# A change to a kernel

A Trainium2 kernel in raw Bass. Each change is traced through the code before it is run; then its result is given, and at the end why.

## The inputs

From the reference program:

~~~python
kernel_name = 'mk_gnn_preln_d4_gnn_r8_49b0ad'
~~~

The reference program's inputs, by name, type and shape:

~~~text
x: float32 [6250, 128]
src: int32 [206250]
dst: int32 [206250]
edge_attr_3: float32 [206250, 3]
edge_weight: float32 [206250]
L0_gnn_W: float32 [128, 128]
L0_gnn_attn_l: float32 [4, 32]
L0_gnn_attn_r: float32 [4, 32]
L0_gnn_bias: float32 [128]
L0_gnn_Wo: float32 [128, 128]
L0_gnn_bo: float32 [128]
L0_gnn_gamma: float32 [128]
L0_gnn_beta: float32 [128]
L1_gnn_weight: float32 [128, 128]
L1_gnn_lin1_w: float32 [128, 128]
L1_gnn_lin1_b: float32 [128]
L1_gnn_lin2_w: float32 [128, 128]
L1_gnn_lin2_b: float32 [128]
L2_gnn_W_up0: float32 [32, 32]
L2_gnn_W_up1: float32 [32, 32]
L2_gnn_mlp_w0: float32 [8, 64]
L2_gnn_mlp_b0: float32 [64]
L2_gnn_mlp_w1: float32 [64, 64]
L2_gnn_mlp_b1: float32 [64]
L2_gnn_mlp_w2: float32 [64, 128]
L2_gnn_mlp_b2: float32 [128]
L2_gnn_W_out0: float32 [64, 32]
L2_gnn_W_out1: float32 [64, 32]
L3_gnn_W: float32 [128, 128]
L3_gnn_bias: float32 [128]
L3_gnn_ln_gamma: float32 [128]
L3_gnn_ln_beta: float32 [128]
~~~

## The kernel

This version passes the check below. Parts that the changes do not touch are left out, as marked.

~~~python
import concourse.bass as bass
from concourse import mybir
from contextlib import ExitStack
import numpy as np
F32, BF16, I32 = mybir.dt.float32, mybir.dt.bfloat16, mybir.dt.int32
ALU = mybir.AluOpType
ACT = mybir.ActivationFunctionType
AX = mybir.AxisListType.X
P = 128
N = 6250
E = 206250
C = 128
H, F = 4, 32
# ... lines 14 to 19 left out
B0 = 16
# ... lines 21 to 25 left out
W0 = 2 * H + C
W1 = C + 1
COPIES = 2 * U
BIG = 1e30
EPS = 1e-5
CI, CJ, CT, CH, CM, CP, CR, CO, CEND = 0, 128, 256, 384, 512, 528, 529, 530, 658
# ... lines 32 to 34 left out
def constants():
# ... lines 36 to 39 left out
    rows = np.arange(H * B0)
    k[:H * B0, CH:CM] = (rows[:, None] // B0) == (np.arange(P)[None, :] // F)
    k[:H * B0, CM:CP] = (rows[:, None] % B0) == np.arange(B0)[None, :]
    k[:, CP] = TN * P + np.arange(P)
# ... lines 44 to 46 left out
class Chain:
    def __init__(self, eng, sem):
        self.eng, self.sem, self.done, self.step, self.per = eng, sem, 0, None, 0
    def loop(self, step, per):
        self.step, self.per, self.n = step, per, 0
    def end(self, times):
        assert self.n == self.per, (self.n, self.per)
        self.done += times * self.per
        self.step = None
    def __call__(self, ins):
        ins.then_inc(self.sem, 1)
        if self.step is None:
            self.done += 1
            self.eng.wait_ge(self.sem, self.done)
        else:
            self.n += 1
            self.eng.wait_ge(self.sem, self.step * self.per + (self.done + self.n))
# ... lines 64 to 82 left out
def build(nc, a, out):
# ... lines 84 to 96 left out
    with ctx:
# ... lines 98 to 104 left out
        def alloc(stack):
            def sb(name, shape, dt=F32):
                return stack.enter_context(nc.sbuf_tensor(name, shape, dt))
            def ps(name, shape, dt=F32):
                return stack.enter_context(nc.psum_tensor(name, shape, dt))
# ... lines 110 to 114 left out
            return sb, ps, sem
# ... lines 116 to 120 left out
        K = sb("K", [P, CEND])
# ... lines 122 to 128 left out
        ident = K[:, CI:CJ]
        lane = K[:, CJ:CT]
        def nodes(table, width):
            return table[0:TN * P, :].rearrange("(t p) c -> p t c", p=P)[:, :, 0:width]
        def one_hots(dst, n):
            return nc.vector.tensor_tensor(
                dst, lane.unsqueeze(1).to_broadcast([P, dst.shape[1], P]),
                REL[:, bass.ds(n * dst.shape[1], dst.shape[1])].unsqueeze(2).to_broadcast([P, dst.shape[1], P]),
                ALU.is_equal)
# ... lines 138 to 144 left out
        with ExitStack() as st:
            sb, ps, sem = alloc(st)
# ... lines 147 to 156 left out
            with nc.Block() as block:
                @block.sync
                def _(sp):
                    sp.dma_start(K[:, :], a["consts"]).then_inc(s_in, 16)
# ... lines 161 to 175 left out
                def _(act):
                    lengths = a["weight_rows"].rearrange("t e -> (t e)").rearrange("(q k) -> q k", q=RQ)
                    groups = basis.rearrange("(q f g) h i e -> q f g h i e", q=RQ, f=2)
                    for half in range(2):
# ... lines 180 to 186 left out
                        nc.scalar.activation(radius, radius, ACT.Square, bias=K[0:NB * RQ, CR:CR + 1],
# ... lines 188 to 215 left out
        def node_stage(L, width, table, load, n_load, prepare, ones=0, extra=None, scale=None, clear=False):
            with ExitStack() as st:
                sb, ps, sem = alloc(st)
# ... lines 219 to 227 left out
                psT = ps(f"psT{L}", [P, 8, C])
                psM = ps(f"psM{L}", [P, 8, 2 * C])
# ... lines 230 to 233 left out
                with nc.Block() as block:
# ... lines 235 to 267 left out
                                nc.vector.tensor_copy(extra[:, at, 0:C], psM[:, 0:TG, C:2 * C])
                                nc.vector.tensor_copy(extra[:, at, C:2 * C], psT[:, 0:TG, :])
                            if scale is None:
                                nc.vector.tensor_copy(TAB[:, at, 0:width], psM[:, 0:TG, 0:width]).then_inc(s_done, 1)
                            else:
                                nc.vector.tensor_tensor(TAB[:, at, 0:width], psM[:, 0:TG, 0:width],
                                                        scale[:, at].unsqueeze(2).to_broadcast([P, TG, width]), ALU.mult).then_inc(s_done, 1)
                        with dve.Fori(0, steps - 1) as g:
                            dve.wait_ge(s_t, g + 1)
                            nc.vector.tensor_scalar(turn[:, :, :], hn[:, bass.ds((g + 1) * TG, TG), :], 0.0, None, ALU.max).then_inc(s_rows, 1)
                            dve.wait_ge(s_prod, g + 1)
                            store(bass.ds(g * TG, TG))
                        dve.wait_ge(s_prod, steps)
                        store(slice((steps - 1) * TG, TN))
                    @block.scalar
                    def _(act):
                        act.wait_ge(s_var, 1)
                        nc.scalar.activation(var[:, :], var[:, :], ACT.Sqrt).then_inc(s_sqrt, 1)
                        with act.Fori(0, steps) as g:
                            act.wait_ge(s_t, g + 1)
                            nc.scalar.copy(turned[:, :, :], psT[:, 0:TG, :]).then_inc(s_ht, 1)
                    @block.tensor
                    def _(pe):
                        with pe.Fori(0, steps) as g:
                            pe.wait_ge(s_rows, g + 1)
                            for i in range(TG):
                                last = nc.tensor.transpose(psT[:, i, :], turn[:, i, :], ident)
                            last.then_inc(s_t, 1)
                            pe.wait_ge(s_ht, g + 1)
                            for i in range(TG):
                                if extra is None:
                                    last = nc.tensor.matmul(psM[:, i, 0:width], turned[:, i, :], WT[:, :], start=True, stop=True)
                                else:
                                    nc.tensor.matmul(psM[:, i, 0:C], turned[:, i, :], WT[:, :], start=True, stop=True)
                                    nc.tensor.matmul(psM[:, i, C:2 * C], turned[:, i, :], WX[:, 0:C], start=True, stop=True)
                                    last = nc.tensor.matmul(psT[:, i, :], turned[:, i, :], WX[:, C:2 * C], start=True, stop=True)
                            last.then_inc(s_prod, 1)
                            pe.wait_ge(s_done, g + 1)
        def load0(sp, WT, WX, s_w):
            sp.dma_start(WT[:, 0:C], a["L0_gnn_W"]).then_inc(s_w, 16)
            for i, name in enumerate(("L0_gnn_attn_l", "L0_gnn_attn_r")):
                row = a[name].rearrange("h f -> (h f)").unsqueeze(0)
                sp.dma_start(WX[:, i * C:(i + 1) * C], row.to_broadcast([P, C])).then_inc(s_w, 16)
        def prepare0(link, WT, WX):
            for i in range(2):
                part = WX[:, i * C:(i + 1) * C]
                link(nc.vector.tensor_tensor(part, WT[:, 0:C], part, ALU.mult))
                link(nc.vector.reduce_sum(WT[:, C + i * H:C + (i + 1) * H], part.rearrange("p (h f) -> p h f", h=H), axis=AX))
        node_stage(0, W0, table0, load0, 3, prepare0)
        with ExitStack() as st:
            sb, ps, sem = alloc(st)
            R0 = H * B0
            CNT = HN[0:1, :]
            R = 4
            last = BATCHES - 1
            index = sb("index0", [P, R, B0], I32)
            rows = sb("rows0", [P, R, B0, W0])
            er = sb("er0", [P, R, B0, H])
            hot = sb("hot0", [P, 2, B0, P])
            hotT = sb("hotT0", [P, 2, 4, P])
            drow = sb("drow0", [R0, R, P])
            cut = sb("cut0", [R0, P + 1])
            score = sb("score0", [P, H, B0])
            scoreR = sb("scoreR0", [R0, P])
            low = sb("low0", [R0, P])
            top = sb("top0", [R0, P])
            shifted = sb("shifted0", [R0, P + 1])
            carryC = sb("carryC0", [R0, 1])
            tail = sb("tail0", [1, R0])
            run = sb("run0", [1, H, B0 + 1])
            carry = sb("carry0", [1, H, B0])
            prob = sb("prob0", [P, 2, B0, H, F])
            fadeL = sb("fadeL0", [R0, P])
            fade = sb("fade0", [P, 2, B0])
            sameR = sb("sameR", [1, T], BF16)
            sameC = sb("sameC", [1, T], BF16)
            lasts = rows[0:1, :, :, :].rearrange("o s t c -> o (s t c)").bitcast(I32)[:, 0:T]
            first_f = hot[0:1, 0, :, :].rearrange("o t e -> o (t e)")[:, 0:T]
            last_f = hot[0:1, 1, :, :].rearrange("o t e -> o (t e)")[:, 0:T]
            zero = sb("zero", [P, W1])
# ... lines 348 to 354 stand in the diff
                     "s_carry", "s_carryC", "s_shift", "s_exp", "s_probR", "s_fadeL", "s_fade", "s_msg", "s_sum", "s_free",
                     "s_batch", "s_chain", "s_out")
            s_count, s_prob, s_zero, s_clear = (sem(n + "_e0") for n in ("s_count", "s_prob", "s_zero", "s_clear"))
            (s_last, s_ready, s_hot, s_turn, s_hotT, s_er, s_score, s_scoreR, s_low, s_tail, s_carry, s_carryC, s_shift,
             s_exp, s_probR, s_fadeL, s_fade, s_msg, s_sum, s_free, s_batch, s_chain, s_out) = (sem(n + "_e0") for n in names)
            s_rows = gathered0
            s_index, s_erw, s_drow = (sem(n, R) for n in ("s_index_e0", "s_erw_e0", "s_drow_e0"))
            with nc.Block() as block:
                @block.sync
                def _(sp):
                    sp.dma_start(lasts, a["dst_last"]).then_inc(s_last, 16)
                    def load(n, g, r):
                        sp.wait_ge(s_batch, n + 1)
                        sp.dma_start(index[:, r, :], a["src_batches"][bass.ds(n, 1), :, :].rearrange("b p t -> (b p) t")).then_inc(s_index[r], 16)
                        for h in range(H):
                            sp.dma_start(drow[h * B0:(h + 1) * B0, r, :], dst_f[bass.ds(n * B0, B0), :]).then_inc(s_drow[r], 16)
                        for k in range(B0):
                            if k % U == 0:
                                firsts = windows(sp, n * B0 + k)
                            sp.dma_start(er[:, r, k, :], table0[bass.ds(firsts[k % U], P), C + H:C + 2 * H]).then_inc(s_erw[r], 16)
                    ring(sp, BATCHES, R, load)
                    for r in range(R):
                        sp.wait_ge(s_index[r], 16 * uses(BATCHES, R, r))
                        sp.wait_ge(s_drow[r], 16 * H * uses(BATCHES, R, r))
                        sp.wait_ge(s_erw[r], 16 * B0 * uses(BATCHES, R, r))
                    sp.wait_ge(s_batch, R + BATCHES)
                    sp.dma_start(count_d.unsqueeze(0), CNT[:, :]).then_inc(s_out, 16)
                    sp.wait_ge(s_out, 16)
                @block.gpsimd
                def _(pool):
                    def gather(n, g, r):
                        pool.wait_ge(s_index[r], 16 * g + 16)
                        pool.nop(nofuse=True)
                        for k in range(B0):
                            nc.gpsimd.indirect_dma_start(
                                out=rows[:, r, k, :], out_offset=None, in_=table0[:, :],
                                in_offset=bass.IndirectOffsetOnAxis(ap=index[:, r, k:k + 1], axis=0)).then_inc(s_rows[r], 16)
                    ring(pool, BATCHES, R, gather)
                    for r in range(R):
                        pool.wait_ge(s_rows[r], 16 * B0 * uses(BATCHES, R, r))
                @block.scalar
                def _(act):
                    act.wait_ge(s_zero, 1)
                    for k in range(COPIES):
                        act.dma_start(sums1[k].rearrange("(t p) c -> p t c", p=P), zero[:, :].unsqueeze(1).to_broadcast([P, NPAD // P, W1])).then_inc(s_clear, 16)
                    def step(n, g, r):
                        for q in range(B0 // 4):
                            act.wait_ge(s_turn, n * (B0 // 4) + (q + 1))
                            nc.scalar.copy(hotT[:, q % 2, :, :], psH[:, q % 2, :, :]).then_inc(s_hotT, 1)
                        act.wait_ge(s_shift, n + 1)
                        nc.scalar.activation(shifted[:, :], shifted[:, :], ACT.Exp).then_inc(s_exp, 1)
                        act.wait_ge(s_probR, n + 1)
                        act.wait_ge(s_batch, n + (R - 1))
                        nc.scalar.copy(prob[:, r % 2, :, :, :], psB[:, 128:128 + R0].rearrange("p (h t) -> p t h", h=H).unsqueeze(3).to_broadcast([P, B0, H, F])).then_inc(s_prob, 1)
                    ring(act, BATCHES, R, step)
                    act.wait_ge(s_clear, 16 * COPIES)
                @block.vector
                def _(dve):
                    link = Chain(dve, s_chain)
                    dve.wait_ge(s_last, 16)
                    link(nc.vector.memset(ACC[:, :, :], 0.0))
                    nc.vector.memset(CNT[:, :], 0.0)
                    nc.vector.memset(one_col[:, :], 1.0)
                    nc.vector.memset(zero[:, :], 0.0).then_inc(s_zero, 1)
                    nc.vector.memset(cut[:, :], 0.0)
                    link(nc.vector.memset(run[:, :, :], -BIG))
                    nc.vector.tensor_copy(first_f, D0[:, :])
                    link(nc.vector.tensor_copy(last_f, lasts))
                    link(nc.vector.memset(sameR[:, :], 1.0))
                    link(nc.vector.memset(sameC[:, :], 1.0))
                    link(nc.vector.tensor_tensor(sameR[:, 1:T], last_f[:, 1:T], last_f[:, 0:T - 1], ALU.not_equal))
                    link(nc.vector.tensor_tensor(sameC[:, 1:T], first_f[:, 1:T], last_f[:, 0:T - 1], ALU.not_equal))
                    link(nc.vector.tensor_scalar(sameR[:, :], sameR[:, :], -BIG, None, ALU.mult))
                    link(nc.vector.tensor_scalar(sameC[:, :], sameC[:, :], -BIG, None, ALU.mult))
                    dve.sem_inc(s_batch, R)
                    dve.sem_inc(s_count, 1)
                    dve.sem_inc(s_free, 2)
# ... lines 432 to 452 stand in the diff
                            scan = nc.vector.tensor_tensor_scan(run[:, h, 1:B0 + 1], sameR[:, bass.ds(n * B0, B0)], tail[:, h * B0:(h + 1) * B0],
                                                                run[:, h, 0:1], ALU.add, ALU.max)
                        link(scan)
# ... lines 456 to 464 stand in the diff
                        nc.vector.tensor_tensor(shifted[:, 0:P], scoreR[:, :], top[:, :], ALU.subtract).then_inc(s_shift, 1)
                        between(12, 14)
# ... lines 467 to 474 stand in the diff
                    def add(n, s, firsts, first, end):
                        for k in range(first, end):
                            at = firsts[k]
                            dve.wait_ge(s_sum, n * B0 + (k + 1))
                            dve.wait_ge(s_count, n * B0 + (k + 1))
                            count = CNT[:, bass.ds(at, P)]
                            nc.vector.tensor_tensor(count, count, psA[0:1, k % 2, 2, :], ALU.add).then_inc(s_count, 1)
                            dve.wait_ge(s_free, n * B0 + (k + 2))
                            node = ACC[:, :, bass.ds(at, 1)]
                            nc.vector.scalar_tensor_tensor(node, node, fade[:, s, k:k + 1], psA[:, k % 2, 0:2, 0:1], ALU.mult, ALU.add)
                            others = ACC[:, :, bass.ds(at + 1, P - 1)]
                            nc.vector.tensor_tensor(others, others, psA[:, k % 2, 0:2, 1:P], ALU.add).then_inc(s_free, 1)
                    def step(n, g, r):
                        firsts = []
                        for k in range(0, B0, U):
                            firsts += windows(dve, n * B0 + k)
                        if isinstance(n, int) and n == last:
                            add(n, r % 2, firsts, 0, B0)
                        else:
                            front(n + 1, g if r < R - 1 else g + 1, (r + 1) % R, lambda first, end: add(n, r % 2, firsts, first, end))
# ... lines 495 to 500 stand in the diff
                    with dve.Fori(0, BATCHES // R) as g:
                        link.loop(g, R * front_links)
                        for r in range(R):
                            step(R * g + r, g, r)
                    link.end(BATCHES // R)
                    step(last, last // R, last % R)
                @block.tensor
                def _(pe):
                    pe.wait_ge(s_ready, 1)
                    def front(n, g, r, between=lambda first, end: None):
                        s = r % 2
                        pe.wait_ge(s_hot, n + 1)
                        pe.wait_ge(s_erw[r], 16 * B0 * g + 16 * B0)
                        for q in range(B0 // 4 + 1):
                            if q < B0 // 4:
# ... lines 516 to 546 stand in the diff
                            pe.wait_ge(s_msg, n + 1)
                        for k in range(first, end):
                            pe.wait_ge(s_free, n * B0 + (k + 1))
                            nc.tensor.matmul(psA[:, k % 2, 0, :], rows[:, r, k, 0:C], hot[:, r % 2, k, :], start=True, stop=True)
                            nc.tensor.matmul(psA[:, k % 2, 1, :], prob[:, r % 2, k, :, :].rearrange("p h f -> p (h f)"), hot[:, r % 2, k, :], start=True, stop=True)
                            nc.tensor.matmul(psA[0:1, k % 2, 2, :], one_col[:, :], hot[:, r % 2, k, :], start=True, stop=True).then_inc(s_sum, 1)
                    def step(n, g, r):
                        if isinstance(n, int) and n == last:
                            sums(n, r, 0, B0)
                        else:
                            front(n + 1, g if r < R - 1 else g + 1, (r + 1) % R, lambda first, end: sums(n, r, first, end))
                    front(0, 0, 0)
                    ring(pe, BATCHES, R, step)
        with ExitStack() as st:
            sb, ps, sem = alloc(st)
            wo = sb("wo", [P, C])
            cols = sb("cols0", [P, 4])
            degree = sb("degree", [P, TN])
            stat = sb("stat0", [P, 4])
            stage = sb("stage0", [P, TG * C])
            psP = ps("psP0", [P, 2, 512])
            psT = ps("psT_f0", [P, 8, C])
            (s_in, s_chain, s_rst, s_proj, s_o, s_free, s_var, s_sqrt, s_deg, s_root, s_stage, s_turn, s_added) = (sem(n + "_f0") for n in (
                "s_in", "s_chain", "s_rst", "s_proj", "s_o", "s_free", "s_var", "s_sqrt", "s_deg", "s_root", "s_stage", "s_turn", "s_added"))
            CH0 = 400
            with nc.Block() as block:
                @block.sync
                def _(sp):
                    sp.dma_start(wo[:, :], a["L0_gnn_Wo"]).then_inc(s_in, 16)
                    for i, name in enumerate(("bias", "bo", "gamma", "beta")):
                        sp.dma_start(cols[:, i:i + 1], a["L0_gnn_" + name].unsqueeze(1)).then_inc(s_in, 16)
                    sp.dma_start(degree[:, :], count_d[0:TN * P].rearrange("(t p) -> p t", p=P), allow_slow_non_contiguous=True).then_inc(s_in, 16)
                    sp.wait_ge(s_in, 16 * 6)
                @block.vector
                def _(dve):
                    link = Chain(dve, s_chain)
                    sums, total = ACC[:, 0, :], ACC[:, 1, :]
                    link(nc.vector.tensor_scalar(total, total, 1e-30, None, ALU.max))
                    link(nc.vector.reciprocal(total, total))
                    link(nc.vector.tensor_tensor(sums, sums, total, ALU.mult))
                    dve.wait_ge(s_in, 16 * 6)
                    nc.vector.tensor_scalar(sums, sums, cols[:, 0:1], None, ALU.add).then_inc(s_rst, 1)
                    nc.vector.tensor_scalar(degree[:, :], degree[:, :], 1.0, None, ALU.add).then_inc(s_deg, 1)
                    with dve.Fori(0, NPAD // CH0 // 2) as g:
                        for s in range(2):
                            dve.wait_ge(s_proj, 2 * g + (s + 1))
                            nc.vector.tensor_scalar(HN[:, bass.ds((2 * g + s) * CH0, CH0)], psP[:, s, 0:CH0], cols[:, 1:2], None, ALU.add).then_inc(s_o, 1)
                    dve.wait_ge(s_o, NPAD // CH0)
                    o = HN[:, 0:N]
                    link(nc.vector.reduce_sum(stat[:, 0:1], o, axis=AX))
                    link(nc.vector.tensor_scalar(stat[:, 0:1], stat[:, 0:1], 1.0 / N, None, ALU.mult))
                    link(nc.vector.tensor_scalar(HN[:, :], HN[:, :], stat[:, 0:1], None, ALU.subtract))
                    link(nc.vector.tensor_tensor(total[:, 0:N], o, o, ALU.mult))
                    link(nc.vector.reduce_sum(stat[:, 1:2], total[:, 0:N], axis=AX))
                    nc.vector.tensor_scalar(stat[:, 1:2], stat[:, 1:2], 1.0 / N, EPS, ALU.mult, ALU.add).then_inc(s_var, 1)
                    dve.wait_ge(s_sqrt, 1)
                    nc.vector.reciprocal(DINV[:, :], degree[:, :])
                    link(nc.vector.reciprocal(stat[:, 1:2], stat[:, 1:2]))
                    link(nc.vector.tensor_tensor(stat[:, 2:3], stat[:, 1:2], cols[:, 2:3], ALU.mult))
                    dve.sem_inc(s_root, 1)
                    with dve.Fori(0, TN // TG) as g:
                        dve.wait_ge(s_turn, g + 1)
                        nc.vector.tensor_tensor(X[:, bass.ds(g * TG, TG), :], X[:, bass.ds(g * TG, TG), :], psT[:, 0:TG, :], ALU.add).then_inc(s_added, 1)
                @block.scalar
                def _(act):
                    act.wait_ge(s_deg, 1)
                    nc.scalar.activation(degree[:, :], degree[:, :], ACT.Sqrt)
                    act.wait_ge(s_var, 1)
                    nc.scalar.activation(stat[:, 1:2], stat[:, 1:2], ACT.Sqrt).then_inc(s_sqrt, 1)
                    act.wait_ge(s_root, 1)
                    with act.Fori(0, TN // TG) as g:
                        nc.scalar.activation(stage[:, :], HN[:, bass.ds(g * TG * C, TG * C)], ACT.Identity, bias=cols[:, 3:4], scale=stat[:, 2:3]).then_inc(s_stage, 1)
                        act.wait_ge(s_turn, g + 1)
                @block.tensor
                def _(pe):
                    pe.wait_ge(s_rst, 1)
                    with pe.Fori(0, NPAD // CH0 // 2) as g:
                        for s in range(2):
                            nc.tensor.matmul(psP[:, s, 0:CH0], wo[:, :], ACC[:, 0, bass.ds((2 * g + s) * CH0, CH0)], start=True, stop=True).then_inc(s_proj, 1)
                        pe.wait_ge(s_o, 2 * g + 2)
                    with pe.Fori(0, TN // TG) as g:
                        pe.wait_ge(s_stage, g + 1)
                        for i in range(TG):
                            last = nc.tensor.transpose(psT[:, i, :], stage[:, i * C:(i + 1) * C], ident)
# ... lines 631 to 639 left out
        with ExitStack() as st:
            sb, ps, sem = alloc(st)
# ... lines 642 to 655 left out
            psX = ps("psX1", [P, 2, U, P])
            psV = ps("psV1", [P, 2, U, 2 * P])
            (s_in, s_chain, s_same, s_hot, s_mix, s_mixed, s_rows, s_index, s_done) = (sem(n + "_e1") for n in (
                "s_in", "s_chain", "s_same", "s_hot", "s_mix", "s_mixed", "s_rows", "s_index", "s_done"))
            s_srow, s_win = (sem(n, R) for n in ("s_srow_e1", "s_win_e1"))
            s_added = scattered1
            with nc.Block() as block:
# ... lines 663 to 677 left out
                def _(dve):
# ... lines 679 to 683 left out
                    def step(n, g, r):
# ... lines 685 to 692 left out
                        last.then_inc(s_hot, 1)
                        dve.wait_ge(s_same, n + 1)
                        link(nc.vector.tensor_tensor(before[:, :, :], same[:, s, :, :], K[:, CT:CH].unsqueeze(1).to_broadcast([P, U, P]), ALU.mult))
                        link(nc.vector.reduce_max(later[:, :], before[:, :, :], axis=AX))
                        link(nc.vector.tensor_scalar(place[:, :], tile_src, -1.0, K[:, CP:CP + 1], ALU.mult, ALU.add))
# ... lines 698 to 728 left out
                def _(pe):
                    def step(n, g, r):
                            s = r % 2
                            pe.wait_ge(s_hot, n + 1)
# ... lines 733 to 758 left out
        with ExitStack() as st:
            sb, ps, sem = alloc(st)
# ... lines 761 to 799 left out
        with ExitStack() as st:
            sb, ps, sem = alloc(st)
# ... lines 802 to 822 left out
            hot = sb("hot2", [P, 2, U, P])
# ... lines 824 to 826 left out
            psA = ps("psA2", [P, 2, 2 * P])
            psW = ps("psW2", [P, 2, U, P])
            psS = ps("psS2", [P, 4, 2, 2 * P])
            (s_in, s_chain, s_root, s_sq, s_begin, s_h0, s_h1, s_h1p, s_h2, s_hot, s_w, s_mid, s_sum, s_free, s_dot, s_dot3, s_q1, s_set) = (sem(n + "_e2") for n in (
                "s_in", "s_chain", "s_root", "s_sq", "s_begin", "s_h0", "s_h1", "s_h1p", "s_h2", "s_hot", "s_w", "s_mid", "s_sum", "s_free", "s_dot", "s_dot3", "s_q1", "s_set"))
            s_rows = gathered2
            s_index, s_base = (sem(n, R) for n in ("s_index_e2", "s_base_e2"))
            with nc.Block() as block:
# ... lines 835 to 878 left out
                def _(dve):
# ... lines 880 to 894 left out
                    link(nc.vector.tensor_scalar(b2row[0:3, :], b2hi[:, :], K[0:3, 0:1], None, ALU.mult))
                    link(nc.vector.scalar_tensor_tensor(b2row[0:3, :], b2mid[:, :], K[0:3, 1:2], b2row[0:3, :], ALU.mult, ALU.add))
                    link(nc.vector.scalar_tensor_tensor(b2row[0:3, :], b2lo[:, :], K[0:3, 2:3], b2row[0:3, :], ALU.mult, ALU.add))
# ... lines 898 to 908 left out
                    def add(n, firsts, u):
                        if firsts is not None:
# ... lines 911 to 913 left out
                            nc.vector.tensor_tensor(own, own, psS[:, u, :, 0:P], ALU.add).then_inc(s_free, 1)
                    def messages(n, g, r, before=None):
                        s = r % 2
                        one_hots(hot[:, s, :, :], n).then_inc(s_hot, 1)
# ... lines 918 to 953 left out
                def _(pe):
                    def radial(n, g, r, between=(lambda: None, lambda: None)):
                        pe.wait_ge(s_base[r], 16 * g + 16)
                        nc.tensor.matmul(psA[:, 0, :], w0[:, :], base[:, r, :], start=True, stop=True).then_inc(s_h0, 1)
                        between[0]()
                        pe.wait_ge(s_h1, n + 1)
                        nc.tensor.matmul(psA[:, 1, :], w1[:, :], h1[:, :], start=True, stop=True).then_inc(s_h1p, 1)
                        between[1]()
                        pe.wait_ge(s_h2, n + 1)
                        for u in range(U):
                            nc.tensor.matmul(psW[:, r % 2, u, :], h2[:, r % 2, (u % 2) * P:(u % 2 + 1) * P], w2[:, u // 2, :], start=True, stop=False)
                            done = nc.tensor.matmul(psW[:, r % 2, u, :], three[:, :], b2row[:, :], start=False, stop=True)
                        done.then_inc(s_w, 1)
                    def sums(n, r, tiles):
                        for u in tiles:
                            pe.wait_ge(s_free, n * U + (u + 1))
                            for b in range(2):
                                done = nc.tensor.matmul(psS[:, u, b, 0:P], mid[:, r % 2, u, b * C:(b + 1) * C], hot[:, r % 2, u, :], start=True, stop=True)
                            done.then_inc(s_sum, 1)
                    def step(n, g, r):
                        pe.wait_ge(s_hot, n + 1)
# ... lines 975 to 983 left out
        def finish(L, load, n_load, prepare):
            with ExitStack() as st:
                sb, ps, sem = alloc(st)
                WA = sb(f"WA{L}", [P, 2, C])
                stage = sb(f"stage{L}", [P, TG * C])
                psP = ps(f"psP{L}", [P, 2, 512])
                psT = ps(f"psT_f{L}", [P, 8, C])
                s_in, s_ready, s_chain, s_proj, s_stage, s_turn, s_added = (sem(f"{n}_f{L}") for n in (
                    "s_in", "s_ready", "s_chain", "s_proj", "s_stage", "s_turn", "s_added"))
                with nc.Block() as block:
# ... lines 994 to 1013 left out
                    def _(pe):
                        pe.wait_ge(s_ready, 1)
                        with pe.Fori(0, TN // TG) as g:
# ... lines 1017 to 1022 left out
                            for i in range(TG):
                                last = nc.tensor.transpose(psT[:, i, :], stage[:, i * C:(i + 1) * C], ident)
                            last.then_inc(s_turn, 1)
                            pe.wait_ge(s_added, g + 1)
        with ExitStack() as st:
            sb, ps, sem = alloc(st)
# ... lines 1029 to 1049 left out
        with ExitStack() as st:
            sb, ps, sem = alloc(st)
# ... lines 1052 to 1055 left out
            hot = sb("hot3", [P, 2, U, P])
            psS = ps("psS3", [P, 4, 512])
            s_chain, s_hot, s_sum, s_free, s_done = (sem(n + "_e3") for n in ("s_chain", "s_hot", "s_sum", "s_free", "s_done"))
            s_rows = gathered3
            s_index = sem("s_index_e3", R)
            with nc.Block() as block:
# ... lines 1062 to 1082 left out
                def _(dve):
# ... lines 1084 to 1087 left out
                    one_hots(hot[:, 0, :, :], 0).then_inc(s_hot, 1)
                    def add(n, g, r):
                        if not (isinstance(n, int) and n == last):
                            one_hots(hot[:, (r + 1) % 2, :, :], n + 1).then_inc(s_hot, 1)
                        firsts = windows(dve, n * U)
                        for u in range(U):
                            dve.wait_ge(s_sum, n * U + (u + 1))
                            own = ACC[:, 0, bass.ds(firsts[u], P)]
                            nc.vector.tensor_tensor(own, own, psS[:, u, 0:P], ALU.add).then_inc(s_free, 1)
# ... lines 1097 to 1100 left out
                def _(pe):
                    def sums(n, g, r):
                        pe.wait_ge(s_hot, n + 1)
                        pe.wait_ge(s_rows[r], 16 * U * g + 16 * U)
                        for u in range(U):
                            pe.wait_ge(s_free, n * U + (u + 1))
                            nc.tensor.matmul(psS[:, u, 0:P], rows[:, r, u, :], hot[:, r % 2, u, :], start=True, stop=True).then_inc(s_sum, 1)
                    ring(pe, EDGE_GROUPS, R, sums)
        with ExitStack() as st:
            sb, ps, sem = alloc(st)
# ... lines 1111 to 1117 left out
            psT = ps("psT_f3", [P, 8, C])
            s_in, s_chain, s_stage, s_turn, s_added, s_var, s_sqrt = (sem(n + "_f3") for n in (
                "s_in", "s_chain", "s_stage", "s_turn", "s_added", "s_var", "s_sqrt"))
            with nc.Block() as block:
# ... lines 1122 to 1135 left out
                def _(pe):
                    with pe.Fori(0, TN // TG) as g:
                        pe.wait_ge(s_stage, g + 1)
                        for i in range(TG):
                            done = nc.tensor.transpose(psT[:, i, :], stage[:, i * C:(i + 1) * C], ident)
                        done.then_inc(s_turn, 1)
# ... lines 1142 to 1208 left out
~~~

## The check

Each version is built for the chip and then run in the instruction-level simulator with its race detector on. The run must end, and the outputs must be finite and agree with the reference within bounds. A version can fail by a data race, a semaphore race, a deadlock, NaN or inf, wrong values, a read of memory that it has not written, or a refusal by the build. The simulator fills memory that was never written with NaN and refuses most reads of bytes that still belong to an earlier tile.

## Change 1, to the kernel above

~~~diff
--- before.py
+++ after.py
@@ -348,7 +348,7 @@
             one_col = sb("one_col", [P, 1])
             psH = ps("psH0", [P, 2, 4, P])
             psE = ps("psE0", [P, 512])
-            psS = ps("psS0", [R0, 512])
+            psS = ps("psS0", [P, 512])
             psB = ps("psB0", [P, 512])
             psA = ps("psA0", [P, 2, 4, P])
             names = ("s_last", "s_ready", "s_hot", "s_turn", "s_hotT", "s_er", "s_score", "s_scoreR", "s_low", "s_tail",
@@ -432,21 +432,20 @@
                     dve.sem_inc(s_ready, 1)
                     def front(n, g, r, between=lambda first, end: None):
                         s = r % 2
-                        one_hots(hot[:, s, :, :], n).then_inc(s_hot, 1)
                         dve.wait_ge(s_drow[r], 16 * H * g + 16 * H)
                         link(nc.vector.tensor_tensor(cut[:, 1:P], drow[:, r, 1:P], drow[:, r, 0:P - 1], ALU.not_equal))
                         link(nc.vector.tensor_scalar(cut[:, 1:P], cut[:, 1:P], -BIG, None, ALU.mult))
-                        between(0, 8)
+                        between(0, 6)
                         dve.wait_ge(s_er, n + 1)
                         dve.wait_ge(s_rows[r], 16 * B0 * g + 16 * B0)
                         link(nc.vector.tensor_tensor(score[:, :, :], rows[:, r, :, C:C + H].rearrange("p t h -> p h t"),
                                                      psE[:, 0:R0].rearrange("p (t h) -> p h t", t=B0), ALU.add))
                         nc.vector.scalar_tensor_tensor(score[:, :, :], score[:, :, :], 0.2, score[:, :, :], ALU.mult, ALU.max).then_inc(s_score, 1)
+                        between(6, 8)
+                        dve.wait_ge(s_scoreR, n + 1)
+                        link(nc.vector.tensor_copy(scoreR[:, :], psS[0:R0, 0:P]))
+                        nc.vector.tensor_tensor_scan(low[:, :], cut[:, 0:P], scoreR[:, :], -BIG, ALU.add, ALU.max).then_inc(s_low, 1)
                         between(8, 10)
-                        dve.wait_ge(s_scoreR, n + 1)
-                        link(nc.vector.tensor_copy(scoreR[:, :], psS[:, 0:P]))
-                        nc.vector.tensor_tensor_scan(low[:, :], cut[:, 0:P], scoreR[:, :], -BIG, ALU.add, ALU.max).then_inc(s_low, 1)
-                        between(10, 11)
                         dve.wait_ge(s_tail, n + 1)
                         link(nc.vector.tensor_copy(tail[:, :], psB[0:1, 0:R0]))
                         for h in range(H):
@@ -456,9 +455,9 @@
                         nc.vector.tensor_tensor(carry[:, :, :], run[:, :, 0:B0], sameC[:, bass.ds(n * B0, B0)].unsqueeze(1).to_broadcast([1, H, B0]), ALU.add).then_inc(s_carry, 1)
                         dve.wait_ge(s_carry, n + 1)
                         link(nc.vector.tensor_copy(run[:, :, 0:1], run[:, :, B0:B0 + 1]))
-                        between(11, 12)
+                        between(10, 12)
                         dve.wait_ge(s_carryC, n + 1)
-                        link(nc.vector.tensor_copy(carryC[:, :], psS[:, 256:257]))
+                        link(nc.vector.tensor_copy(carryC[:, :], psS[0:R0, 256:257]))
                         link(nc.vector.tensor_tensor_scan(low[:, :], cut[:, 0:P], scoreR[:, :], carryC[:, :], ALU.add, ALU.max))
                         link(nc.vector.tensor_tensor_scan(top[:, ::-1], cut[:, P:0:-1], low[:, ::-1], -BIG, ALU.add, ALU.max))
                         nc.vector.tensor_tensor(shifted[:, P:P + 1], carryC[:, :], top[:, 0:1], ALU.subtract)
@@ -467,8 +466,9 @@
                         dve.wait_ge(s_exp, n + 1)
                         nc.vector.tensor_scalar(fadeL[:, :], K[0:R0, CH:CM], shifted[:, P:P + 1], None, ALU.mult).then_inc(s_fadeL, 1)
                         between(14, 16)
+                        one_hots(hot[:, 1 - s, :, :], n + 1).then_inc(s_hot, 1)
                         dve.wait_ge(s_fade, n + 1)
-                        link(nc.vector.tensor_copy(fade[:, s, :], psE[:, 256:256 + B0]))
+                        link(nc.vector.tensor_copy(fade[:, s, :], psS[:, 384:384 + B0]))
                         dve.wait_ge(s_prob, n + 1)
                         nc.vector.tensor_tensor(rows[:, r, :, 0:C], rows[:, r, :, 0:C], prob[:, s, :, :, :].rearrange("p t h f -> p t (h f)"),
                                                 ALU.mult).then_inc(s_msg, 1)
@@ -495,6 +495,7 @@
                         dve.wait_ge(s_free, (n + 1) * B0 + 2)
                         dve.sem_inc(s_batch, 1)
                     front_links = 11
+                    one_hots(hot[:, 0, :, :], 0).then_inc(s_hot, 1)
                     link.loop(0, front_links)
                     front(0, 0, 0)
                     link.end(1)
@@ -516,31 +517,31 @@
                                 for k in range(4):
                                     done = nc.tensor.transpose(psH[:, q % 2, k, :], hot[:, s, 4 * q + k, :], ident)
                                 done.then_inc(s_turn, 1)
-                            if q < B0 // 4:
-                                between(2 * q, 2 * q + 2)
                             if q > 0:
                                 pe.wait_ge(s_hotT, n * (B0 // 4) + q)
                                 for k in range(4 * q - 4, 4 * q):
-                                    done = nc.tensor.matmul(psE[:, k * H:(k + 1) * H], hotT[:, (q - 1) % 2, k % 4, :], er[:, r, k, :], start=True, stop=True)
-                        done.then_inc(s_er, 1)
-                        between(8, 10)
+                                    last_er = nc.tensor.matmul(psE[:, k * H:(k + 1) * H], hotT[:, (q - 1) % 2, k % 4, :], er[:, r, k, :], start=True, stop=True)
+                                if q < B0 // 4:
+                                    between(2 * q - 2, 2 * q)
+                        last_er.then_inc(s_er, 1)
+                        between(6, 8)
                         pe.wait_ge(s_score, n + 1)
                         pe.nop(nofuse=True)
-                        nc.tensor.transpose(psS[:, 0:P], score[:, :, :].rearrange("p h t -> p (h t)"), ident).then_inc(s_scoreR, 1)
-                        between(10, 11)
+                        nc.tensor.transpose(psS[0:R0, 0:P], score[:, :, :].rearrange("p h t -> p (h t)"), ident).then_inc(s_scoreR, 1)
+                        between(8, 10)
                         pe.wait_ge(s_low, n + 1)
                         pe.nop(nofuse=True)
                         nc.tensor.transpose(psB[0:1, 0:R0], low[:, P - 1:P], ident[0:R0, 0:R0]).then_inc(s_tail, 1)
-                        between(11, 12)
+                        between(10, 12)
                         pe.wait_ge(s_carry, n + 1)
                         pe.nop(nofuse=True)
-                        nc.tensor.transpose(psS[:, 256:257], carry[:, :, :].rearrange("o h t -> o (h t)"), ident[0:1, 0:1]).then_inc(s_carryC, 1)
+                        nc.tensor.transpose(psS[0:R0, 256:257], carry[:, :, :].rearrange("o h t -> o (h t)"), ident[0:1, 0:1]).then_inc(s_carryC, 1)
                         between(12, 14)
                         pe.wait_ge(s_exp, n + 1)
                         pe.nop(nofuse=True)
                         nc.tensor.transpose(psB[:, 128:128 + R0], shifted[:, 0:P], ident[0:R0, 0:R0]).then_inc(s_probR, 1)
                         pe.wait_ge(s_fadeL, n + 1)
-                        nc.tensor.matmul(psE[:, 256:256 + B0], fadeL[:, :], K[0:R0, CM:CP], start=True, stop=True).then_inc(s_fade, 1)
+                        nc.tensor.matmul(psS[:, 384:384 + B0], fadeL[:, :], K[0:R0, CM:CP], start=True, stop=True).then_inc(s_fade, 1)
                         between(14, 16)
                     def sums(n, r, first, end):
                         if first == 0:
~~~

### Trace

1. Diff inventory, in order.
 - psS grows from [R0, 512] to [P, 512], still 2 KiB per partition.
 - DVE `front` loses `one_hots(hot[:, s], n)` at its top. It gains `one_hots(hot[:, 1 - s], n + 1)` after `between(14, 16)`.
 - DVE splits become (0,6), (6,8), (8,10), (10,12), (12,14), (14,16). psS reads are sliced to `0:R0`.
 - The fade copy reads psS columns 384:400, formerly psE 256:272.
 - One primer `one_hots(hot[:, 0], 0)` precedes `link.loop`.
 - PE `between` calls move behind the er matmuls, `done` becomes `last_er`, and the fade matmul targets psS.

2. Shapes. `fadeL` is [64, 128] and `K[0:R0, CM:CP]` is [64, 16], so the output is [128, 16] and psS needs 128 partitions. Columns 384:400 lie inside the 512-column bank, apart from 0:128 and 256:257. The transposes give [64, 128] and [64, 1], matching `psS[0:R0, 0:P]` and `psS[0:R0, 256:257]`. PE writes fp32 to PSUM, and VectorE may read it. Every matmul in the diff has `start=True`; the Trainium skill's PSUM page says the clear touches bits, not data, and no accumulation is open in psS. Shapes close.

3. Does PE write the psS bank while DVE reads it?
 - The score transpose waits `s_score >= n + 1`. DVE's preceding fade copy was a `link`, so it finished before s_score rose.
 - The carryC transpose waits s_carry, after the linked scoreR copy.
 - The fade matmul waits `s_fadeL >= n + 1`, after the linked carryC copy.
 - Each DVE read waits s_scoreR, s_carryC or s_fade, and PE's next psS write waits on DVE again. ScalarE does not touch psS.
 The skill's bank × quadrant rule is met.

4. psE now holds only the er products in columns 0:64. DVE reads them in a linked add before s_score(n); PE waits for s_score(n) before reaching the er matmuls of n+1. `last_er` ends as the k=15 matmul at q=4, and the skill says matmuls complete in program order, so s_er covers all sixteen.

5. Could the earlier one-hot write destroy a slot still being read? In `front(1)`, s=1 and the new write goes to hot[0] for batch 2. hot[0] is read by `sums(0)`. `between(14, 16)` runs `add(0, ...)` through k=15, which waits `s_sum >= 16`; each increment sits on the third matmul. All readers are done. In a middle `front(50)`, hot[1] is rewritten after s_sum reaches 49*16+16 = 800, the end of sums(49). Front transposes of that slot are older in PE order. This closes on the wait in `add`.

6. Startup. `first_f` and `last_f` live in hot[0:1, 0] and hot[0:1, 1]. Their last readers are the linked sameR and sameC instructions, ahead of the primer. `front(0)` has an empty `between` and writes hot[1] for batch 1, which has no PE reader yet. The primer makes s_hot 1 and front(n) makes it n+2. PE asks n+1 in front(n), always already supplied by the primer or the previous front. One engine increments it, so no other increment meets the wait.

7. Hand run of the handshake. s_free starts at 2, so PE product k needs DVE adds through k-2.
 - PE q=1,2,3 issue products 0-1, 2-3, 4-5. DVE `between(0, 6)` consumes them before waiting s_er.
 - After s_er, PE products 6,7 need adds 4,5, already done. DVE posts s_score and takes adds 6,7.
 - PE transposes the score, then products 8,9 need adds 6,7, which DVE performs before s_scoreR.
 - DVE posts s_low before adds 8,9. PE posts s_tail, then products 10,11 need adds 8,9, which precede DVE's wait on s_tail.
 - DVE posts s_carry before adds 10,11; PE has issued those products before waiting s_carry.
 - Products 12,13 need adds 10,11, which precede the s_carryC wait. DVE posts s_shift before adds 12,13.
 - PE posts s_probR, then s_fade; products 14,15 need adds 12,13, which precede the s_exp wait.
 No cycle, and both lists cover 0 to 15 once.

8. psH and hotT. Transposes for q=2 reuse bank 0 after PE waited for copy 0 at q=1. ScalarE's copy 2 reuses hotT[0] after s_turn from q=2, which follows the er matmuls that read copy 0. Moving `between` behind them leaves this order. Across batches, q=4 waits for the fourth copy before the next batch. Closed.

9. Link count: cut twice, score, scoreR, tail, scan, run, carryC, low, top, fade give 11, equal to `front_links = 11`. The one-hot is not linked.

10. Last batch. With `last = BATCHES - 1` and `front(n + 1)` inside the loop, `front(last)` requests one-hots for n = BATCHES. Does `REL[:, bass.ds(BATCHES * B0, B0)]` stay inside REL? REL's width and T are in left-out lines. If E/128 = 1611.3 rounds to 1616 tiles, the read starts at column 1616. The result is used by nobody: step(last) calls only `add` and `sums` on hot[last % 2], while this goes to the other slot. The extra s_hot increment meets no wait. Only the width of REL could turn this read into an out-of-bounds access, and no printed line gives that.

11. psB: the next tail transpose follows s_low(n+1), which DVE posts after waiting s_prob(n), so ScalarE's read is finished.

12. Weighing. Bank order, slot reuse and the handshake close on printed waits. The riskiest new access that the lines can decide is the early write to hot[1 - s], closed by `dve.wait_ge(s_sum, n * B0 + (k + 1))` at k=15. The residual risk is the REL read one batch past the last, an out-of-bounds read if REL has no spare columns. The printed lines establish no fault, so the forecast is a pass with real doubt kept for that read.

Verdict before the run: it passes the check (chance of passing: 57 in 100).

### Result

The version passed the check.

## Why change 1 passed

A near version failed with a data race:

~~~text
PsumBankConflict: PSUM bank conflict (core 0): PE WRITE(psE0) and the earlier DVE READ(psE0) both use PSUM bank 2, partitions 0-31, and nothing orders them: the earlier instruction is DVE instruction #75 and engine PE is only synchronized with DVE instructions through #74.
Prior Instruction I-1706 : DVE TensorCopy wait:S[s_fade_e0]>=1 out=[dt.float32@fade0_set:[[32, 128], [1, 16]]] in=[dt.float32@psE0_set+256:[[512, 128], [1, 16]]]  update:S[s_chain_e0]++1
[cut]
~~~

From that version to this one (the hunks that bear on the fault; 4 others are left out):

~~~diff
--- before.py
+++ after.py
@@ -349,5 +349,5 @@
             psH = ps("psH0", [P, 2, 4, P])
             psE = ps("psE0", [P, 512])
-            psS = ps("psS0", [R0, 512])
+            psS = ps("psS0", [P, 512])
             psB = ps("psB0", [P, 512])
             psA = ps("psA0", [P, 2, 4, P])
@@ -469,5 +469,5 @@
                         one_hots(hot[:, 1 - s, :, :], n + 1).then_inc(s_hot, 1)
                         dve.wait_ge(s_fade, n + 1)
-                        link(nc.vector.tensor_copy(fade[:, s, :], psE[:, 256:256 + B0]))
+                        link(nc.vector.tensor_copy(fade[:, s, :], psS[:, 384:384 + B0]))
                         dve.wait_ge(s_prob, n + 1)
                         nc.vector.tensor_tensor(rows[:, r, :, 0:C], rows[:, r, :, 0:C], prob[:, s, :, :, :].rearrange("p t h f -> p t (h f)"),
@@ -542,5 +542,5 @@
                         nc.tensor.transpose(psB[:, 128:128 + R0], shifted[:, 0:P], ident[0:R0, 0:R0]).then_inc(s_probR, 1)
                         pe.wait_ge(s_fadeL, n + 1)
-                        nc.tensor.matmul(psE[:, 256:256 + B0], fadeL[:, :], K[0:R0, CM:CP], start=True, stop=True).then_inc(s_fade, 1)
+                        nc.tensor.matmul(psS[:, 384:384 + B0], fadeL[:, :], K[0:R0, CM:CP], start=True, stop=True).then_inc(s_fade, 1)
                         between(14, 16)
                     def sums(n, r, first, end):
~~~

The weakest place is the fade product. The change moves `one_hots(hot[:, 1 - s, :, :], n + 1).then_inc(s_hot, 1)` ahead of the linked fade copy, so PE's `pe.wait_ge(s_hot, n + 1)` no longer proves that copy finished. The `between` calls also moved: the er matmuls at q = 1 now precede the first `sums`, whose `pe.wait_ge(s_msg, n + 1)` would cover it.

In the near version the fade matmul wrote psE 256:272 and DVE copied it from there. The next front's er matmuls write psE 0:64, other columns of the same bank. The message names the fade TensorCopy as #75, with PE synchronized only through #74, which is likely the moved one-hot.

The passing version puts fade in `psS[:, 384:384 + B0]`. psE then has only the linked score read, finished before s_score, on which PE waits before its next er matmul. PE's next psS write is the score transpose behind `pe.wait_ge(s_score, n + 1)`, posted after the fade copy. In the kernel before the change, the one-hot came after the linked copy, and `between(0, 2)` ran `sums` first. The Trainium skill's PSUM page gives the rule: guard by bank × quadrant, not by address.

On a chip. No chip run of this version is shown, and a pass in the simulator leaves that open.

The trace in hindsight. The forecast was right. Steps 3 and 4 decided it: psS is guarded by s_score, s_carry and s_fadeL, and psE by the linked score read before s_score. Step 12 ranked the early write to `hot[1 - s]` as riskiest, while the near run shows the fade bank was the tight place; the trace never noted that s_hot stopped covering the fade copy. Step 10 rested on left-out lines, the width of REL and a guessed padding to 1616 tiles. The pass settles that doubt for the simulator: the extra one-hot read was not refused.

To carry over. When a signalling instruction moves ahead of a linked PSUM read, look for another wait that still orders that read before the other engine's next write anywhere in the same bank × quadrant, disjoint columns included.
